# A change to a kernel

A Trainium2 kernel in raw Bass for eight cores. Each change is traced through the code before it is run; then its result is given, and at the end why.

## The inputs

From the reference program:

~~~python
kernel_name = 'mk_seq_preln_d1_jaxref_1024_0b9fb0'
def setup_inputs(seed: int = 0):
    np.random.seed(seed)
    _w = jnp.asarray
    def _L0_attn_setup():
        import jax, jax.numpy as jnp
        import numpy as np
        D_MODEL = 1024
        NUM_HEADS = 16
        HEAD_DIM = D_MODEL // NUM_HEADS
        BATCH = 4
        SEQ = 2048
        def circulant(x, c, b):
            d = c.shape[0]
            y = jnp.fft.irfft(jnp.fft.rfft(x, axis=-1) * jnp.fft.rfft(c), n=d, axis=-1)
            return y + b
        key = jax.random.key(seed)
        ks = jax.random.split(key, 9)
        scale = 1.0 / np.sqrt(D_MODEL)
        inp = {'x': jax.random.normal(ks[0], (BATCH, SEQ, D_MODEL), dtype=jnp.float32), 'wq_c': jax.random.normal(ks[1], (D_MODEL,), dtype=jnp.float32) * scale, 'wq_b': jnp.zeros((D_MODEL,), dtype=jnp.float32), 'wk_c': jax.random.normal(ks[2], (D_MODEL,), dtype=jnp.float32) * scale, 'wk_b': jnp.zeros((D_MODEL,), dtype=jnp.float32), 'wv_c': jax.random.normal(ks[3], (D_MODEL,), dtype=jnp.float32) * scale, 'wv_b': jnp.zeros((D_MODEL,), dtype=jnp.float32), 'wo_c': jax.random.normal(ks[4], (D_MODEL,), dtype=jnp.float32) * scale, 'wo_b': jnp.zeros((D_MODEL,), dtype=jnp.float32)}
        return inp
    _L0_attn_in = _L0_attn_setup()
    def _L0_ffn_setup():
        import jax, jax.numpy as jnp
        import numpy as np
        B, S, D = (1, 2048, 1024)
        E, K, F = (8, 2, 1408)
        NS = 2
        SCALE = 2.5
        def _swiglu_mlp(x, wg, wu, wd):
            return jax.nn.silu(x @ wg) * (x @ wu) @ wd
        key = jax.random.key(seed)
        ks = jax.random.split(key, 8)
        s = 0.02
        return {'hidden_states': jax.random.normal(ks[0], (B, S, D), jnp.float32), 'gate_w': jax.random.normal(ks[1], (E, D), jnp.float32) * s, 'w_gate': jax.random.normal(ks[2], (E, D, F), jnp.float32) * s, 'w_up': jax.random.normal(ks[3], (E, D, F), jnp.float32) * s, 'w_down': jax.random.normal(ks[4], (E, F, D), jnp.float32) * s, 'sw_gate': jax.random.normal(ks[5], (D, F * NS), jnp.float32) * s, 'sw_up': jax.random.normal(ks[6], (D, F * NS), jnp.float32) * s, 'sw_down': jax.random.normal(ks[7], (F * NS, D), jnp.float32) * s}
    _L0_ffn_in = _L0_ffn_setup()
    _d = {
        "L0_attn_x": _L0_attn_in["x"],
        "L0_attn_wq_c": _L0_attn_in["wq_c"],
        "L0_attn_wq_b": _L0_attn_in["wq_b"],
        "L0_attn_wk_c": _L0_attn_in["wk_c"],
        "L0_attn_wk_b": _L0_attn_in["wk_b"],
        "L0_attn_wv_c": _L0_attn_in["wv_c"],
        "L0_attn_wv_b": _L0_attn_in["wv_b"],
        "L0_attn_wo_c": _L0_attn_in["wo_c"],
        "L0_attn_wo_b": _L0_attn_in["wo_b"],
        "L0_ffn_gate_w": _L0_ffn_in["gate_w"],
        "L0_ffn_w_gate": _L0_ffn_in["w_gate"],
        "L0_ffn_w_up": _L0_ffn_in["w_up"],
        "L0_ffn_w_down": _L0_ffn_in["w_down"],
        "L0_ffn_sw_gate": _L0_ffn_in["sw_gate"],
        "L0_ffn_sw_up": _L0_ffn_in["sw_up"],
        "L0_ffn_sw_down": _L0_ffn_in["sw_down"],
    }
    _x0 = _d["L0_attn_x"]
    _d["L0_attn_x"] = jax.random.normal(jax.random.fold_in(jax.random.key(seed), 1), (4, 4096, 1024), dtype=_x0.dtype)
    del _x0
    return _d
~~~

## The kernel

This version passes the check below. Parts that the changes do not touch are left out, as marked.

~~~python
import numpy as np
from contextlib import ExitStack
import concourse.bass as bass
import concourse.mybir as mybir
from concourse.bass_utils import run_bass_kernel_spmd
F32 = mybir.dt.float32
BF16 = mybir.dt.bfloat16
I32 = mybir.dt.int32
AF = mybir.ActivationFunctionType
ALU = mybir.AluOpType
AX = mybir.AxisListType
SEQ, OWN, D = 4096, 2048, 1024
NDT = 8
NH, HD, NPAIR = 16, 64, 8
NTF, NTO = 32, 16
NCH = 4
NKC = 8
E, F, FS = 8, 1408, 2816
EPS = 1e-5
NFT, NFS = 11, 22
BLK = 256
NBLK = OWN * 2 // BLK + E - 1
NSLOT = NBLK * BLK
NPR = (NFT + 1) // 2
NPC = 2 * NDT + NFT
UA, UR = 0, 2 * NFS
UB = UR + NPR * NBLK
DA, DR = 0, 16
DB = DR + 4 * NBLK
SPC = 32
SPP = SPC * NCH
NSTEP = SPP * NPAIR
NPT = 6
NQK = NCH + NKC
NJOB = NQK + 8
NGRP = NJOB // 2
GRP_STEPS, GRP_WORK = 12, 11
def group_slots(q):
    return 2 * NDT if 2 * q < NQK else 8 * NDT
def slots_at(u):
    q, i = u // GRP_STEPS, u % GRP_STEPS
    if q >= NGRP or i >= GRP_WORK:
        return q, range(0)
    n, f = group_slots(q) // 2, (GRP_WORK + 1) // 2
    lo, hi = (0, f) if i < f else (f, GRP_WORK)
    w = [4 if (u - i + k) % SPC == 1 else 1 for k in range(lo, hi)]
    done = (0 if i < f else n)
    return q, range(done + n * sum(w[:i - lo]) // sum(w), done + n * sum(w[:i - lo + 1]) // sum(w))
def jobs_at(u):
    q, i = u // GRP_STEPS, u % GRP_STEPS
    return (2 * q, 2 * q + 1) if q < NGRP and i == GRP_WORK - 1 else ()
def oproj_job(T, dh):
    c = T // 4
    return (0, 12, 24, 32)[c] + 2 * (T % 4) + dh
def transpose_job(T):
    c = T // 4
    return (8, 20, 40, 44)[c] + T % 4
def oproj_through(at):
    return max(0, min(64, (64 * (at - 13) + 17) // 18))
def build_program():
    nc = bass.Bass("TRN2", target_bir_lowering=False)
    xf = nc.dram_tensor("xf", [SEQ, D], F32, kind="ExternalInput").ap()
    cq = nc.dram_tensor("cq", [NPAIR, 128, NDT, 128], F32, kind="ExternalInput").ap()
    ck = nc.dram_tensor("ck", [NPAIR, 128, NDT, 128], F32, kind="ExternalInput").ap()
    cv = nc.dram_tensor("cv", [NPAIR, 128, NDT, 128], F32, kind="ExternalInput").ap()
    co = nc.dram_tensor("co", [D, D], F32, kind="ExternalInput").ap()
    bT = nc.dram_tensor("bT", [128, 4 * NDT], F32, kind="ExternalInput").ap()
    bvR = nc.dram_tensor("bvR", [128, D], F32, kind="ExternalInput").ap()
    boR = nc.dram_tensor("boR", [128, D], F32, kind="ExternalInput").ap()
    gwT = nc.dram_tensor("gwT", [D, E], F32, kind="ExternalInput").ap()
    wg = nc.dram_tensor("wg", [E, D, F], F32, kind="ExternalInput").ap()
    wu = nc.dram_tensor("wu", [E, D, F], F32, kind="ExternalInput").ap()
    wd = nc.dram_tensor("wd", [E, F, D], F32, kind="ExternalInput").ap()
    sgu = nc.dram_tensor("sgu", [NFT, 128, 2, NDT, 256], F32, kind="ExternalInput").ap()
    swd = nc.dram_tensor("swd", [2, 128, NFS, 512], F32, kind="ExternalInput").ap()
    out = nc.dram_tensor("out", [OWN, D], F32, kind="ExternalOutput").ap()
    x1s = nc.dram_tensor("x1s", [NTO, 128, D], F32, kind="Internal").ap()
    wgb = nc.dram_tensor("wgb", [E * 128, NDT * F], BF16, kind="Internal").ap()
    wub = nc.dram_tensor("wub", [E * 128, NDT * F], BF16, kind="Internal").ap()
    wdb = nc.dram_tensor("wdb", [E * 128, NFT * D], BF16, kind="Internal").ap()
    xsd = nc.dram_tensor("xsd", [NSLOT, D], BF16, kind="Internal").ap()
    ysd = nc.dram_tensor("ysd", [NSLOT, D], BF16, kind="Internal").ap()
    xr = xf.rearrange("(t p) d -> t p d", p=128)
    outr = out.rearrange("(t p) d -> t p d", p=128)
    with ExitStack() as ctx:
        En = ctx.enter_context
        def sem(name):
            return En(nc.semaphore(name))
        consts = En(nc.sbuf_tensor("consts", [128, 8], F32))
        C_EPS = consts[:, 0:1]
        C_NHALF = consts[:, 1:2]
        identB = En(nc.sbuf_tensor("identB", [128, 128], BF16))
        umat = En(nc.sbuf_tensor("umat", [128, 128], BF16))
        ones = En(nc.sbuf_tensor("ones", [128, 128], BF16))
        biasT = En(nc.sbuf_tensor("biasT", [128, 4 * NDT], F32))
        bv_sb = En(nc.sbuf_tensor("bv_sb", [128, D], F32))
        gw_sb = En(nc.sbuf_tensor("gw_sb", [128, NDT, E], BF16))
        m_ssq = En(nc.sbuf_tensor("m_ssq", [128, NTF], F32))
        m_rstd = En(nc.sbuf_tensor("m_rstd", [128, NTF], F32))
        bst = En(nc.sbuf_tensor("bst", [128, NTF, 12], F32))
        m_mv = En(nc.sbuf_tensor("m_mv", [128, NTF, 2], F32))
        m_negms = En(nc.sbuf_tensor("m_negms", [128, NTF], F32))
        gs_sb = En(nc.sbuf_tensor("gs_sb", [128, 2, 512], BF16))
        tab = En(nc.sbuf_tensor("tab", [128, 441], F32))
# ... lines 105 to 109 left out
        widx = En(nc.sbuf_tensor("widx", [128, NBLK], I32))
        sloti = En(nc.sbuf_tensor("sloti", [128, 2, NTO], I32))
        rt_w1 = En(nc.sbuf_tensor("rt_w1", [128, NTO], F32))
        rt_w2 = En(nc.sbuf_tensor("rt_w2", [128, NTO], F32))
        def at(name, shape, dtype, offset):
            return nc.alloc_sbuf_tensor_at(name, shape, dtype, offset=offset)
        OUT_AT, XN_AT, S2_AT, TOP_AT = 28640, 61408, 126944, 212960
        outT = at("outT", [128, NPAIR, OWN], BF16, OUT_AT)
# ... lines 118 to 122 left out
        with ExitStack() as c1:
            cc = c1.enter_context
            psT = [cc(nc.psum_tensor(f"psT{i}", [128, D], BF16)) for i in range(2)]
        with ExitStack() as c2:
# ... lines 127 to 133 left out
            PT = at("PT", [128, NPT, 1024], BF16, S2_AT + 61440)
            osb = at("osb", [128, 2, 1024], F32, S2_AT + 73728)
            invl = at("invl", [128, 2, 512], F32, S2_AT + 81920)
            psS = [cc(nc.psum_tensor(f"psS{i}", [128, 1024], F32)) for i in range(2)]
            psO = cc(nc.psum_tensor("psO", [128, 1024], F32))
            psP = [cc(nc.psum_tensor(f"psP{i}", [128, 512], F32)) for i in range(2)]
        xn2T = at("xn2T", [128, NDT, OWN], BF16, OUT_AT)
        xn2n = at("xn2n", [128, NTO, D], BF16, XN_AT)
        co_sb = at("co_sb", [128, NDT, D], BF16, XN_AT + 32768)
        xo = [at("xo0", [128, 4, D], F32, XN_AT + 49152), at("xo1", [128, 4, D], F32, TOP_AT)]
        E_AT = XN_AT
# ... lines 145 to 149 left out
        SET_AT = [XN_AT + 32768, XN_AT + 32768 + 67584]
# ... lines 151 to 153 left out
        WS_AT = [S2_AT, SET_AT[1]]
        wS = [[at(f"wS{h}{i}", [128, 2, NDT, 256], BF16, WS_AT[h] + 8192 * i) for i in range(2)] for h in range(2)]
        WD_AT = [[SET_AT[0], S2_AT + 61440], [SET_AT[0], SET_AT[0] + 22528]]
# ... lines 157 to 162 left out
        C_AT = SET_AT[0] + 45056
# ... lines 164 to 166 left out
        R_AT = SET_AT[0] + 22528
# ... lines 168 to 184 left out
        with ExitStack() as c5:
            cc = c5.enter_context
            psGU = [cc(nc.psum_tensor(f"psGU{i}", [128, 512], F32)) for i in range(4)]
            psD = [cc(nc.psum_tensor(f"psD{i}", [128, 512], F32)) for i in range(2)]
            psX = [cc(nc.psum_tensor(f"psX{i}", [128, 512], F32)) for i in range(2)]
        psXb = [psX[i][:].bitcast(BF16) for i in range(2)]
        s_init = sem("init")
        s_const = sem("const")
        s_bias, s_gw, s_bv = sem("bias"), sem("gw"), sem("bv")
        s_xA = [sem(f"xA{i}") for i in range(8)]
        s_bn, s_mv, s_astat, s_neg = sem("bn"), sem("mv"), sem("astat"), sem("neg")
        s_xn, s_xnTp, s_xnTe = sem("xn"), sem("xnTp"), sem("xnTe")
        s_qk0, s_v0, s_qk0E, s_v0E = sem("qk0"), sem("v0"), sem("qk0E"), sem("v0E")
        s_wq = [sem(f"wq{i}") for i in range(2)]
        s_wk = [sem(f"wk{i}") for i in range(2)]
        s_wv = [sem(f"wv{i}") for i in range(2)]
        s_proj, s_projE = sem("proj"), sem("projE")
        s_qk, s_exp, s_pv = sem("qk"), sem("exp"), sem("pv")
        s_pvH, s_projH = sem("pvH"), sem("projH")
        s_cpA, s_cpB, s_rec, s_norm = sem("cpA"), sem("cpB"), sem("rec"), sem("norm")
        s_wo, s_bo, s_stg, s_z, s_tab = sem("wo"), sem("bo"), sem("stg"), sem("z"), sem("tab")
        s_xo = [sem(f"xo{i}") for i in range(2)]
        s_xb, s_job, s_jobE = sem("xb"), sem("job"), sem("jobE")
        s_x1st = [sem(f"x1st{i}") for i in range(2)]
        s_bn2, s_mv2, s_rs2, s_neg2, s_xn2 = sem("bn2"), sem("mv2"), sem("rs2"), sem("neg2"), sem("xn2")
        s_lg, s_rt, s_art, s_rk, s_M = sem("lg"), sem("rt"), sem("art"), sem("rk"), sem("M")
        s_slot, s_widx, s_sc = sem("slot"), sem("widx"), sem("sc")
        s_wS = [sem(f"wS{i}") for i in range(2)]
        s_wdS = [sem(f"wdS{i}") for i in range(2)]
        s_wgR = [sem(f"wgR{i}") for i in range(2)]
        s_wuR = [sem(f"wuR{i}") for i in range(2)]
        s_wdR = [sem(f"wdR{i}") for i in range(2)]
# ... lines 217 to 230 left out
        N_NORM = 2 * NCH * NPAIR
        def ws_level(h, q):
            return 16 * (q // 2 + 1 + h * (6 - q % 2))
        def sync_program(sp):
            for t in range(NTF):
                if t >= 8:
                    sp.wait_ge(s_xn, t - 7)
                sp.dma_start(out=xst[:, t % 8, :], in_=xr[t]).then_inc(s_xA[t % 8], 16)
            sp.wait_ge(s_proj, NJOB)
            sp.wait_ge(s_tab, 2)
            sp.dma_start(out=xsd.rearrange("(n p) d -> p n d", p=128),
                         in_=zt[:].rearrange("p (o d) -> p o d", o=1).broadcast_to([128, 2 * NBLK, D])
                         ).then_inc(s_z, 16)
            def load_xo(c):
                sp.dma_start(out=xo[c % 2][:],
                             in_=xr[4 * c:4 * c + 4].rearrange("t p d -> p t d")).then_inc(s_xo[c % 2], 16)
            sp.wait_ge(s_proj, NJOB * (NPAIR - 1))
            sp.wait_ge(s_z, 16)
            load_xo(0)
            load_xo(1)
            for T in range(NTO):
                c = T // 4
                if T % 4 == 0 and c in (1, 2):
                    sp.wait_ge(s_x1st[(c - 1) % 2], 64)
                    sp.wait_ge(s_xn2, 4 * c)
                    load_xo(c + 1)
                sp.wait_ge(s_jobE, oproj_job(T, 1) + 1)
                sp.dma_start(out=x1s[T], in_=xo[c % 2][:, T % 4, :]).then_inc(s_x1st[c % 2], 16)
            sp.wait_ge(s_x1st[0], 128)
            sp.wait_ge(s_x1st[1], 128)
            sp.wait_ge(s_xn2, NTO)
            def load_x1a(d):
                sp.dma_start(out=x1a[d % 8],
                             in_=x1s[d % 8, :, (d // 8) * 512:(d // 8 + 1) * 512]).then_inc(s_x1aL[d % 8], 16)
            def load_xs(j):
                sp.dma_start(out=xsN[j % 2][:],
                             in_=xsd[BLK * j:BLK * (j + 1), :].rearrange("(s p) d -> p s d", p=128)
                             ).then_inc(s_xs[j % 2], 16)
# ... lines 269 to 296 left out
            def load_ob(T):
                sp.dma_start(out=obuf[:, T % 3, :], in_=x1s[T]).then_inc(s_obL[T % 3], 16)
# ... lines 299 to 314 left out
        def gpsimd_program(gp):
            def load_pair(p):
                b = p % 2
                gp.dma_start(out=ckp[b][:], in_=ck[p]).then_inc(s_wk[b], 16)
                gp.dma_start(out=cvp[b][:], in_=cv[p]).then_inc(s_wv[b], 16)
                gp.dma_start(out=cqp[b][:], in_=cq[p]).then_inc(s_wq[b], 16)
# ... lines 321 to 350 left out
            def stage(i):
                e, t = i // NPC, i % NPC
                rows = slice(128 * e, 128 * (e + 1))
                if t < 2 * NDT:
                    m, t = t // NDT, t % NDT
                    gp.dma_start(out=(wgb, wub)[m][rows, t * F:(t + 1) * F],
                                 in_=(wg, wu)[m][e, 128 * t:128 * (t + 1), :]).then_inc(s_stg, 16)
                else:
                    t -= 2 * NDT
                    gp.dma_start(out=wdb[rows, t * D:(t + 1) * D],
                                 in_=wd[e, 128 * t:128 * (t + 1), :]).then_inc(s_stg, 16)
# ... lines 362 to 364 left out
            for u in range(0, SPP * (NPAIR - 1), 4):
# ... lines 366 to 371 left out
                if u % SPP == 0 and p < NPAIR:
                    if p > 2:
                        gp.wait_ge(s_proj, NJOB * (p - 2))
                    load_pair(p)
                till = NPC * E * (u + 4) // (SPP * (NPAIR - 1))
# ... lines 377 to 379 left out
            def load_ws(h, q):
                gp.dma_start(out=wS[h][q % 2][:], in_=sgu[q]).then_inc(s_wS[q % 2], 16)
            def load_wdS(h, dh):
                gp.dma_start(out=wdS[h][dh][:], in_=swd[dh]).then_inc(s_wdS[dh], 16)
            def load_wd1(i):
                dh, f = i // 4, slice((0, 6, 11, 17)[i % 4], (6, 11, 17, 22)[i % 4])
                gp.dma_start(out=wdS[1][dh][:, f, :], in_=swd[dh, :, f, :]).then_inc(s_wdS[dh], 16)
            gp.wait_ge(s_proj, NJOB * (NPAIR - 1))
            gp.wait_ge(s_projE, NJOB * (NPAIR - 1))
            gp.dma_start(out=bv_sb[:], in_=boR).then_inc(s_bo, 16)
            gp.dma_start(out=co_sb[:], in_=co.rearrange("(t p) n -> p t n", p=128)).then_inc(s_wo, 16)
            gp.wait_ge(s_pv, SPP * (NPAIR - 1))
            load_ws(0, 0)
            load_ws(0, 1)
# ... lines 394 to 400 left out
            def scatter(i):
                T, k = i // 2, i % 2
                gp.indirect_dma_start(out=xsd[:, :],
                                      out_offset=bass.IndirectOffsetOnAxis(ap=sloti[:, k, T:T + 1], axis=0),
                                      in_=xn2n[:, T, :], in_offset=None).then_inc(s_sc, 16)
            for q in range(2, NFT):
                gp.wait_ge(s_gu, 2 * (UA + 4 * (q - 1)))
                load_ws(0, q)
                if q == 3:
                    gp.wait_ge(s_job, oproj_job(NTO - 1, 1) + 1)
                    gp.wait_ge(s_x1st[0], 128)
                    gp.wait_ge(s_xn2, 12)
                    load_wdS(0, 0)
                if q == 4:
                    gp.wait_ge(s_norm, N_NORM)
                    load_wdS(0, 1)
                if q == 5:
# ... lines 418 to 423 left out
            def gather_w(dst, src, j):
                return gp.indirect_dma_start(out=dst[:], out_offset=None, in_=src[:, :],
                                             in_offset=bass.IndirectOffsetOnAxis(ap=widx[:, j:j + 1], axis=0))
# ... lines 427 to 453 left out
            for q in range(2, NFT):
                gp.wait_ge(s_gu, 2 * (UB + 4 * (q - 1)))
                load_ws(1, q)
                for n in range(2 * (q - 2), min(NTO, 2 * (q - 1))):
                    T = (n + 8) % NTO
# ... lines 459 to 468 left out
        def tensor_program(pe):
# ... lines 470 to 507 left out
            def project(p, q, m):
                n, b = group_slots(q), p % 2
                ph, i = 2 * m // n, m % (n // 2)
                if m == 0 and q == 0:
                    pe.wait_ge(s_wq[b], 16 * (p // 2 + 1))
                    pe.wait_ge(s_wk[b], 16 * (p // 2 + 1))
                    pe.wait_ge(s_wv[b], 16 * (p // 2 + 1))
                if m == 0 and (p > 1 or q):
                    pe.wait_ge(s_projE, NJOB * (p - 1) + 2 * q)
                if m == n // 2:
                    pe.wait_ge(s_projH, NGRP * (p - 1) + q + 1)
                for half in ((0, 1), (1, 0))[ph]:
                    o, j = 64 * half, 2 * q + (half ^ ph)
                    rows, pj = slice(o, o + 64), psP[half ^ ph]
                    if j < NQK:
                        w, t, dt = (cqp[b], j, i) if j < NCH else (ckp[b], j - NCH, i)
                        mm = pe.matmul(pj[:], w[rows, dt, :], xnT[rows, dt, t * 512:(t + 1) * 512],
                                       start=(ph == 0 and dt == 0), stop=(ph == 1 and dt == NDT - 1),
                                       tile_position=(o, 0))
                    else:
                        k, dt = i // NDT, i % NDT
                        kt = 4 * (j - NQK) + k
                        mm = pe.matmul(pj[:, k * 128:(k + 1) * 128], xnT[rows, dt, kt * 128:(kt + 1) * 128],
                                       cvp[b][rows, dt, :], start=(ph == 0 and i == 0),
                                       stop=(ph == 1 and i == n // 2 - 1), tile_position=(o, 0))
                    if m == n - 1:
                        mm.then_inc(s_proj, 1)
                if m == n // 2 - 1:
                    mm.then_inc(s_projH, 1)
            def scores(g):
# ... lines 538 to 542 left out
                elif u == 0:
                    pe.wait_ge(s_projE, NJOB * p)
                if g >= 2:
                    pe.wait_ge(s_exp, g - 1)
                for h in range(2):
                    rows = slice(64 * h, 64 * (h + 1))
                    mm = pe.matmul(psS[g % 2][:, h * 512:(h + 1) * 512],
                                   KTp[b][rows, kt * 128:(kt + 1) * 128],
                                   QTp[b][rows, c * 512:(c + 1) * 512],
                                   start=True, stop=True, tile_position=(64 * h, 0))
                mm.then_inc(s_qk, 1)
            def values(g, second):
                k, kt, b = g // SPC, g % SPC, (g // SPP) % 2
                if not second:
                    pe.wait_ge(s_exp, g + 1)
                    if kt == 0 and k:
                        pe.wait_ge(s_cpA, k)
                        pe.wait_ge(s_cpB, k)
                else:
                    pe.wait_ge(s_pvH, g + 1)
                for half in ((1, 0) if second else (0, 1)):
                    head = (half + second + kt) % 2
                    rows, o = slice(64 * half, 64 * half + 64), 512 * head
                    mm = pe.matmul(psO[:, o:o + 512], Vp[b][rows, kt, 64 * head:64 * head + 128],
                                   PT[rows, g % NPT, o:o + 512], start=(kt == 0 and not second),
                                   stop=(kt == SPC - 1 and second), tile_position=(64 * half, 0))
                mm.then_inc(s_pv if second else s_pvH, 1)
            def oproj(c, m):
                T, dh, dt = 4 * c + m // 16, m // 8 % 2, m % 8
                n = oproj_job(T, dh)
                if m == 0:
                    pe.wait_ge(s_norm, 2 * (NCH * (NPAIR - 1) + c + 1))
                    pe.wait_ge(s_wo, 16)
                if dt == 0:
                    if n < 2:
                        pe.wait_ge(s_projE, NJOB * (NPAIR - 1))
                    else:
                        pe.wait_ge(s_jobE, n - 1)
                mm = pe.matmul(psX[n % 2][:], outT[:, dt, T * 128:(T + 1) * 128],
                               co_sb[:, dt, dh * 512:(dh + 1) * 512],
                               start=(dt == 0), stop=(dt == NDT - 1))
                if dt == NDT - 1:
                    mm.then_inc(s_job, 1)
            def turn(T):
                n = transpose_job(T)
                pe.wait_ge(s_xn2, T + 1)
                pe.wait_ge(s_jobE, n - 1)
                for dt in range(NDT):
                    mm = pe.transpose(psXb[n % 2][:, dt * 128:(dt + 1) * 128],
                                      xn2n[:, T, dt * 128:(dt + 1) * 128], identB[:])
                mm.then_inc(s_job, 1)
            scores(0)
            scores(1)
            for g in range(NSTEP):
                p, u = g // SPP, g % SPP
                q, slots = slots_at(u)
                first = g % SPC == 1
                if g and not first:
                    values(g - 1, False)
                if g + 2 < NSTEP:
                    scores(g + 2)
                if first:
                    if p + 1 < NPAIR:
                        for m in slots[:-1]:
                            project(p + 1, q, m)
                    values(g - 1, False)
                    if p + 1 < NPAIR:
                        for m in slots[-1:]:
                            project(p + 1, q, m)
                if p + 1 < NPAIR:
                    for m in (() if first else slots):
                        project(p + 1, q, m)
                if g:
                    values(g - 1, True)
                if p + 1 == NPAIR:
                    k, at = u // SPC, u % SPC
                    if k >= 2 and at in (8, 10, 12, 13):
                        turn(4 * (k - 2) + (8, 10, 12, 13).index(at))
                    if k >= 1:
                        for m in range(oproj_through(at - 1), oproj_through(at)):
                            oproj(k - 1, m)
            values(NSTEP - 1, False)
            values(NSTEP - 1, True)
            def shared_unit(h, i):
                u, ft, ch = (UA, UB)[h] + i, i // 2, 2 * h + i % 2
                q, col = ft // 2, (ft % 2) * 128
                pg, pu = psGU[(2 * u) % 4], psGU[(2 * u + 1) % 4]
                if i % 4 == 0:
                    pe.wait_ge(s_wS[q % 2], ws_level(h, q))
                if u >= 2:
                    pe.wait_ge(s_silu, u - 1)
                for dt in range(NDT):
                    mm = pe.matmul(pg[:], wS[h][q % 2][:, 0, dt, col:col + 128],
                                   xn2T[:, dt, ch * 512:(ch + 1) * 512],
                                   start=(dt == 0), stop=(dt == NDT - 1))
                mm.then_inc(s_gu, 1)
                if u >= 2:
                    pe.wait_ge(s_prod, u - 1)
                for dt in range(NDT):
                    mm = pe.matmul(pu[:], wS[h][q % 2][:, 1, dt, col:col + 128],
                                   xn2T[:, dt, ch * 512:(ch + 1) * 512],
                                   start=(dt == 0), stop=(dt == NDT - 1))
                mm.then_inc(s_gu, 1)
            def shared_down(h, d, T, dh):
                n = (DA, DB)[h] + d
                if d == 0:
                    pe.wait_ge(s_prod, (UA, UB)[h] + 2 * NFS)
                if h and d < 2:
                    pe.wait_ge(s_ydE, 4 * NBLK - 1 + d)
                elif h or d >= 2:
                    pe.wait_ge(s_dnE, 16 * h + d - 1)
                pe.wait_ge(s_wdS[dh], 16 + 64 * h)
                for ft in range(NFS):
                    mm = pe.matmul(psD[n % 2][:], prodS[h][:, ft, T * 128:(T + 1) * 128],
                                   wdS[h][dh][:, ft, :], start=(ft == 0), stop=(ft == NFS - 1))
                mm.then_inc(s_dn, 1)
            def turn_slots(j):
                pe.wait_ge(s_xs[j % 2], 16 * (j // 2 + 1))
                for s in range(2):
                    if j:
                        pe.wait_ge(s_xsE, 2 * j - 1 + s)
                    for dt in range(NDT):
                        mm = pe.transpose(psXb[s][:, dt * 128:(dt + 1) * 128],
                                          xsN[j % 2][:, s, dt * 128:(dt + 1) * 128], identB[:])
                    mm.then_inc(s_xsP, 1)
            def routed_unit(j, i):
# ... lines 669 to 681 left out
                pe.wait_ge(s_prod, u - 1)
                for ft in range(2 * i, min(NFT, 2 * i + 2)):
                    for dt in range(NDT):
                        mm = pe.matmul(pu[:, (ft % 2) * BLK:(ft % 2 + 1) * BLK],
# ... lines 686 to 688 left out
            def routed_down(j):
# ... lines 690 to 692 left out
                for s in range(2):
                    for dh in range(2):
                        n = DR + 4 * j + 2 * s + dh
                        if n < DR + 2:
                            pe.wait_ge(s_dnE, n - 1)
                        else:
                            pe.wait_ge(s_ydE, n - DR - 1)
                        for ft in range(NFT):
                            mm = pe.matmul(psD[n % 2][:], prodR[b][:, ft, s * 128:(s + 1) * 128],
                                           wdR[b][:, ft * D + dh * 512:ft * D + (dh + 1) * 512],
                                           start=(ft == 0), stop=(ft == NFT - 1))
                        mm.then_inc(s_dn, 1)
            pe.wait_ge(s_exp, NSTEP)
            pe.wait_ge(s_jobE, 24)
            for i in range(2 * NFS):
                shared_unit(0, i)
                if i == 3:
                    for m in range(64):
                        oproj(3, m)
                if i == 9:
                    for T in range(8, NTO):
                        turn(T)
                if i == 11:
                    pe.wait_ge(s_jobE, 48)
                    pe.wait_ge(s_gw, 16)
                    for T in range(NTO):
                        for dt in range(NDT):
                            mm = pe.matmul(psX[0][:, T * E:(T + 1) * E], xn2T[:, dt, T * 128:(T + 1) * 128],
                                           gw_sb[:, dt, :], start=(dt == 0), stop=(dt == NDT - 1))
                    mm.then_inc(s_lg, 1)
                if i == 15:
                    pe.wait_ge(s_M, 1)
                    mask = rt_M[:].rearrange("p t e -> p (t e)")
                    pe.matmul(psX[0][:, 0:NTO * E], ones[:], mask, start=True, stop=True)
                    pe.matmul(psX[1][:, 0:NTO * E], umat[:], mask, start=True, stop=False)
                    for T in range(NTO - 1):
                        mm = pe.matmul(psX[1][:, (T + 1) * E:NTO * E], ones[:],
                                       rt_M[:, T:T + 1, :].broadcast_to([128, NTO - 1 - T, E]),
                                       start=False, stop=(T == NTO - 2))
# ... lines 732 to 734 left out
            for d in range(16):
                if d < 2:
                    pe.wait_ge(s_cpA, NCH * NPAIR)
                    pe.wait_ge(s_cpB, NCH * NPAIR)
                shared_down(0, d, d % 8, d // 8)
            for j in range(NBLK):
# ... lines 741 to 749 left out
        def scalar_program(act):
            act.wait_ge(s_init, 1)
            for t in range(NTF + 4):
# ... lines 753 to 765 left out
                if t >= 7 and t % 4 == 3:
                    n = (t - 7) // 4
                    if n == 0:
                        act.wait_ge(s_bias, 16)
                    i = n + min(n, NCH)
                    act.wait_ge(s_qk0, i + 1)
                    act.activation(KTp[0][:, n * 512:(n + 1) * 512], psP[i % 2][:], AF.Identity,
                                   bias=biasT[:, NDT:NDT + 1]).then_inc(s_qk0E, 1)
                if t >= 8 and t % 4 == 0 and t // 4 - 2 < NCH:
                    n = t // 4 - 2
                    act.wait_ge(s_qk0, 2 * n + 2)
                    act.activation(QTp[0][:, n * 512:(n + 1) * 512], psP[(2 * n + 1) % 2][:], AF.Identity,
                                   bias=biasT[:, 0:1]).then_inc(s_qk0E, 1)
            def rstd2(c):
                act.wait_ge(s_mv2, 4 * c + 4)
                act.activation(m_ssq[:, 4 * c:4 * c + 4], m_mv[:, 4 * c:4 * c + 4, 1], AF.Ln,
                               bias=C_EPS).then_inc(s_rs2, 1)
                act.wait_ge(s_rs2, 2 * c + 1)
                act.activation(m_rstd[:, 4 * c:4 * c + 4], m_ssq[:, 4 * c:4 * c + 4], AF.Exp,
                               scale=-0.5).then_inc(s_rs2, 1)
            for g in range(NSTEP):
                act.wait_ge(s_qk, g + 1)
                if g >= NPT:
                    act.wait_ge(s_pv, g - NPT + 1)
                act.activation(PT[:, g % NPT, :], psS[g % 2][:], AF.Exp, bias=-12.0,
                               scale=0.125).then_inc(s_exp, 1)
                if g >= NSTEP - SPP:
                    k, at = g % SPP // SPC, g % SPC
                    if k >= 2 and at == 4:
                        rstd2(k - 2)
            rstd2(2)
            def silu(u, w):
                act.wait_ge(s_gu, 2 * u + 1)
                if u >= 2:
                    act.wait_ge(s_prod, u - 1)
                act.activation(gs_sb[:, u % 2, 0:w], psGU[(2 * u) % 4][:, 0:w], AF.Silu).then_inc(s_silu, 1)
            for i in range(2 * NFS):
                silu(UA + i, 512)
                if i == 5:
                    rstd2(3)
                if i == 13:
                    act.wait_ge(s_rt, 15)
                    act.activation(rt_d[:], rt_d[:], AF.Exp).then_inc(s_art, 1)
                    act.activation(rt_e2[:], rt_e2[:], AF.Exp).then_inc(s_art, 1)
            for j in range(NBLK):
                for i in range(NPR):
                    silu(UR + NPR * j + i, BLK * min(2, NFT - 2 * i))
                for s in range(2):
                    if j == 0 and s == 0:
                        for r in range(4, 8):
                            act.wait_ge(s_x1aS[r], 32)
                    if j:
                        act.wait_ge(s_ys[s], 16 * j)
                    for dh in range(2):
                        n = DR + 4 * j + 2 * s + dh
                        act.wait_ge(s_dn, n + 1)
# ... lines 822 to 825 left out
        def vector_program(dve):
            def stats(t):
                dve.wait_ge(s_xA[t % 8], 16 * (t // 8 + 1))
                dve.bn_stats(bst[:, t, 0:6], xst[:, t % 8, 0:512])
                dve.bn_stats(bst[:, t, 6:12], xst[:, t % 8, 512:1024]).then_inc(s_bn, 1)
            def v_out(b, p, kt, pv):
                v = Vp[b][:, kt:kt + 4, :].rearrange("p k (a b) -> p k a b", b=64)[:, :, 0:3:2, :]
                y, bb = bass.broadcast_tensor_aps(
                    pv.rearrange("p (k a b) -> p k a b", k=4, b=64),
                    bv_sb[:, p * 128:(p + 1) * 128].rearrange("p (k a b) -> p k a b", k=1, b=64))
                return dve.tensor_tensor(v, y, bb, ALU.add)
# ... lines 837 to 860 left out
            def project_out(p, j):
                b, pj = p % 2, psP[j % 2]
                dve.wait_ge(s_proj, NJOB * (p - 1) + j // 2 * 2 + 2)
                if j < NCH:
                    if j == 0 and p >= 2:
                        dve.wait_ge(s_qk, SPP * (p - 1))
                    dve.tensor_scalar(QTp[b][:, j * 512:(j + 1) * 512], pj[:],
                                      biasT[:, p:p + 1], None, ALU.add).then_inc(s_projE, 1)
                elif j < NQK:
                    n = j - NCH
                    dve.tensor_scalar(KTp[b][:, n * 512:(n + 1) * 512], pj[:],
                                      biasT[:, NDT + p:NDT + p + 1], None, ALU.add).then_inc(s_projE, 1)
                else:
                    kt = 4 * (j - NQK)
                    if j == NQK and p >= 2:
                        dve.wait_ge(s_pv, SPP * (p - 1))
                    v_out(b, p, kt, pj[:]).then_inc(s_projE, 1)
            def copy_out(k):
                if k >= 2:
                    dve.wait_ge(s_norm, 2 * (k - 1))
                dve.wait_ge(s_pv, SPC * (k + 1))
                dve.tensor_copy(osb[:, k % 2, 0:512], psO[:, 0:512]).then_inc(s_cpA, 1)
                dve.tensor_copy(osb[:, k % 2, 512:1024], psO[:, 512:1024]).then_inc(s_cpB, 1)
            def invert(k, h, i):
                o, d = slice(64 * h, 64 * h + 64), slice(64 - 64 * h, 128 - 64 * h)
                if k >= 2:
                    dve.wait_ge(s_norm, 2 * (k - 1))
                dve.wait_ge(s_cpB if h else s_cpA, k + 1)
                dve.reciprocal(invl[o, k % 2, 128 * i:128 * (i + 1)],
                               osb[d, k % 2, h * 512 + 128 * i:h * 512 + 128 * (i + 1)]).then_inc(s_rec, 1)
            def normalize(k, h):
                o, q = slice(64 * h, 64 * h + 64), slice((k % NCH) * 512, (k % NCH + 1) * 512)
                dve.wait_ge(s_rec, 8 * k + 4 * h + 4)
                dve.tensor_tensor(outT[o, k // NCH, q], osb[o, k % 2, h * 512:(h + 1) * 512],
                                  invl[o, k % 2, :], ALU.mult).then_inc(s_norm, 1)
            def oproj_out(T, dh):
                n, c = oproj_job(T, dh), T // 4
                xt = xo[c % 2][:, T % 4, dh * 512:(dh + 1) * 512]
                if dh == 0:
                    dve.wait_ge(s_xb, T + 1)
                dve.wait_ge(s_job, n + 1)
                dve.tensor_tensor(xt, xt, psX[n % 2][:], ALU.add).then_inc(s_jobE, 1)
                dve.wait_ge(s_jobE, n + 1)
                dve.bn_stats(bst[:, T, 6 * dh:6 * dh + 6], xt).then_inc(s_bn2, 1)
                if dh:
                    dve.wait_ge(s_bn2, 2 * T + 2)
                    dve.bn_aggr(m_mv[:, T, :], bst[:, T, :]).then_inc(s_mv2, 1)
            def norm2(T):
                c = T // 4
                if T % 4 == 0:
                    f = slice(4 * c, 4 * c + 4)
                    dve.wait_ge(s_rs2, 2 * c + 2)
                    dve.scalar_tensor_tensor(m_negms[:, f], m_mv[:, f, 0], -1.0, m_rstd[:, f],
                                             ALU.mult, ALU.mult).then_inc(s_neg2, 1)
                    dve.wait_ge(s_neg2, c + 1)
                dve.tensor_scalar(xn2n[:, T, :], xo[c % 2][:, T % 4, :], m_rstd[:, T:T + 1],
                                  m_negms[:, T:T + 1], ALU.mult, ALU.add).then_inc(s_xn2, 1)
            def turn_out(T):
                n = transpose_job(T)
                dve.wait_ge(s_job, n + 1)
                dve.tensor_copy(xn2T[:, :, T * 128:(T + 1) * 128],
                                psXb[n % 2].rearrange("p (dt c2) -> p dt c2", c2=128)).then_inc(s_jobE, 1)
            def shared_prod(h, i):
                u, ft, cols = (UA, UB)[h] + i, i // 2, slice((i % 2) * 512, (i % 2 + 1) * 512)
                dve.wait_ge(s_gu, 2 * u + 2)
                dve.wait_ge(s_silu, u + 1)
                dve.tensor_tensor(prodS[h][:, ft, cols], psGU[(2 * u + 1) % 4][:], gs_sb[:, u % 2, :],
                                  ALU.mult).then_inc(s_prod, 1)
            def routed_prod(j, i):
                u, w = UR + NPR * j + i, BLK * min(2, NFT - 2 * i)
                if i == 0 and j == 1:
                    for r in range(4, 8):
                        dve.wait_ge(s_x1aS[r], 32)
                if i == 0 and j >= 2:
                    dve.wait_ge(s_dn, DR + 4 * (j - 1))
                dve.wait_ge(s_gu, 2 * u + 2)
                dve.wait_ge(s_silu, u + 1)
                p2 = prodR[j % 2][:].rearrange("p f s -> p (f s)")
                dve.tensor_tensor(p2[:, 512 * i:512 * i + w], psGU[(2 * u + 1) % 4][:, 0:w],
                                  gs_sb[:, u % 2, 0:w], ALU.mult).then_inc(s_prod, 1)
            def turn_slots_out(j):
                for s in range(2):
                    if j >= 2 and s == 0:
                        dve.wait_ge(s_gu, 2 * (UR + NPR * (j - 1)))
                    dve.wait_ge(s_xsP, 2 * j + s + 1)
                    dve.tensor_copy(xsT[j % 2][:, :, s * 128:(s + 1) * 128],
                                    psXb[s].rearrange("p (dt c2) -> p dt c2", c2=128)).then_inc(s_xsE, 1)
            def combine(n):
                T = (n + 8) % NTO
# ... lines 950 to 961 left out
            def per_tile(v):
                return v.rearrange("p (t o) -> p t o", o=1).broadcast_to([128, NTO, E])
            def route_top2():
                dve.wait_ge(s_tab, 2)
                dve.wait_ge(s_x1st[0], 128)
                dve.wait_ge(s_lg, 1)
                dve.tensor_copy(rt_lg[:].rearrange("p t e -> p (t e)"), psX[0][:, 0:NTO * E]).then_inc(s_rt, 1)
                dve.wait_ge(s_rt, 1)
                dve.reduce_max(rt_m1[:], rt_lg[:], axis=AX.X).then_inc(s_rt, 1)
# ... lines 971 to 995 left out
                dve.wait_ge(s_rt, 14)
                dve.tensor_scalar(t_low, t_low, 0.0, None, ALU.is_gt).then_inc(s_rt, 1)
            def route_slots():
                dve.wait_ge(s_rk, 1)
# ... lines 1000 to 1012 left out
                dve.tensor_tensor(rt_be[:], rt_bb[:], rt_nb[:], ALU.add).then_inc(s_rt, 1)
                dve.tensor_scalar(rt_off[:], rt_bb[:], float(BLK), None, ALU.mult).then_inc(s_rt, 1)
                dve.wait_ge(s_rt, 22)
                dve.tensor_tensor(rt_sl[:], psX[1][:, 0:NTO * E].rearrange("p (t e) -> p t e", e=E),
# ... lines 1017 to 1031 left out
                dve.wait_ge(s_rt, 29)
                dve.tensor_scalar(rt_eb[:], rt_eb[:], float(E - 1), 128.0, ALU.min, ALU.mult).then_inc(s_rt, 1)
                dve.wait_ge(s_rt, 30)
                dve.tensor_scalar(widx[:], rt_eb[:], t_pcol, None, ALU.add).then_inc(s_widx, 1)
                dve.wait_ge(s_art, 2)
                dve.reduce_sum(rt_z[:], rt_d[:], axis=AX.X).then_inc(s_rt, 1)
                dve.wait_ge(s_rt, 31)
                dve.scalar_tensor_tensor(rt_w1[:], rt_z[:], 1e-20, rt_e2[:], ALU.mult,
                                         ALU.add).then_inc(s_rt, 1)
                dve.wait_ge(s_rt, 32)
                dve.tensor_scalar(rt_w1[:], rt_w1[:], 1.0, None, ALU.add).then_inc(s_rt, 1)
                dve.wait_ge(s_rt, 33)
                dve.reciprocal(rt_w1[:], rt_w1[:]).then_inc(s_rt, 1)
                dve.wait_ge(s_rt, 34)
                dve.tensor_scalar(rt_w1[:], rt_w1[:], 2.5, None, ALU.mult).then_inc(s_rt, 1)
                dve.wait_ge(s_rt, 35)
                dve.tensor_tensor(rt_w2[:], rt_e2[:], rt_w1[:], ALU.mult).then_inc(s_rt, 1)
                dve.wait_ge(s_rt, 36)
            dve.wait_ge(s_bias, 16)
            dve.wait_ge(s_const, 3)
            for g in range(NSTEP + 16):
                p, u, k, at = g // SPP, g % SPP, g // SPC - 1, g % SPC
                if k >= 0 and at == 0:
                    copy_out(k)
                if p + 1 < NPAIR:
                    for j in jobs_at(u):
                        project_out(p + 1, j)
                if k >= 0 and 2 <= at < 10:
                    invert(k, (at - 2) // 4, (at - 2) % 4)
                if k >= 0 and at in (7, 11):
                    normalize(k, 0 if at == 7 else 1)
                if NSTEP - SPP <= g < NSTEP:
                    c = u // SPC
                    if c >= 2 and at in (5, 6, 7, 9):
                        norm2(4 * (c - 2) + (5, 6, 7, 9).index(at))
                    if c >= 2 and at in (8, 10, 12, 13):
                        turn_out(4 * (c - 2) + (8, 10, 12, 13).index(at))
                    if c >= 1:
                        for m in range(oproj_through(at - 1) // 8, oproj_through(at) // 8):
                            oproj_out(4 * (c - 1) + m // 2, m % 2)
                if g >= NSTEP:
                    if at == 4:
                        shared_prod(0, 0)
                    if at == 9:
                        shared_prod(0, 1)
                    if at in (11, 12, 13, 14):
                        norm2(8 + at - 11)
                    if at == 12:
                        shared_prod(0, 2)
                    if at == 14:
                        shared_prod(0, 3)
            for T in range(12, NTO):
                oproj_out(T, 0)
                oproj_out(T, 1)
            for i in range(4, 2 * NFS):
                shared_prod(0, i)
                if i == 5:
                    for T in range(12, NTO):
                        norm2(T)
                if i == 9:
                    for T in range(8, NTO):
                        turn_out(T)
                if i == 11:
                    route_top2()
# ... lines 1096 to 1125 left out
def _circulant(c):
    c = np.asarray(c, np.float32)
    idx = (np.arange(D)[None, :] - np.arange(D)[:, None]) % D
    return np.ascontiguousarray(c[idx])
def _pairs(w):
    return np.ascontiguousarray(w.reshape(NDT, 128, NPAIR, 128).transpose(2, 1, 0, 3))
def _biasT(b):
    return np.ascontiguousarray(np.asarray(b, np.float32).reshape(NDT, 128).T)
# ... lines 1134 to 1160 left out
    for core in range(8):
# ... lines 1162 to 1169 left out
def kernel(**inputs):
    nc = build_program()
    in_maps = make_inputs(inputs)
    res = run_bass_kernel_spmd(nc, in_maps, core_ids=list(range(8)))
    y = np.empty((4, SEQ, D), np.float32)
    for core in range(8):
        b, h = core // 2, core % 2
        y[b, h * OWN:(h + 1) * OWN] = res.results[core]["out"]
    return y
~~~

## The check

Each version is built for the chip and then run in the instruction-level simulator with its race detector on. The run must end, and the outputs must be finite and agree with the reference within bounds. A version can fail by a data race, a semaphore race, a deadlock, NaN or inf, wrong values, a read of memory that it has not written, or a refusal by the build. The simulator fills memory that was never written with NaN and refuses most reads of bytes that still belong to an earlier tile.

## Change 1, to the kernel above

~~~diff
--- before.py
+++ after.py
@@ -50,13 +50,21 @@
     q, i = u // GRP_STEPS, u % GRP_STEPS
     return (2 * q, 2 * q + 1) if q < NGRP and i == GRP_WORK - 1 else ()
 def oproj_job(T, dh):
-    c = T // 4
-    return (0, 12, 24, 32)[c] + 2 * (T % 4) + dh
+    return 2 * T + dh + (8 if T >= 8 else 0)
 def transpose_job(T):
-    c = T // 4
-    return (8, 20, 40, 44)[c] + T % 4
-def oproj_through(at):
-    return max(0, min(64, (64 * (at - 13) + 17) // 18))
+    return 16 + T if T < 8 else 32 + T
+OPJ_AT, TURN_AT = SPC + 12, 3 * SPC + 12
+def oproj_slots(u):
+    w = u - OPJ_AT
+    if not 0 <= w < 64:
+        return 0, ()
+    i = w % 8
+    return w // 8, range(2 * i, 2 * i + 2) if i < 4 else range(*((8, 11), (11, 14), (14, 16), (0, 0))[i - 4])
+def turn_at(u):
+    w = u - TURN_AT
+    if w < 8:
+        return w // 2 if w >= 0 and w % 2 == 0 else None
+    return 4 + (w - 9) // 2 if w < 17 and w % 2 else None
 def build_program():
     nc = bass.Bass("TRN2", target_bir_lowering=False)
     xf = nc.dram_tensor("xf", [SEQ, D], F32, kind="ExternalInput").ap()
@@ -201,6 +209,7 @@
         s_proj, s_projE = sem("proj"), sem("projE")
         s_qk, s_exp, s_pv = sem("qk"), sem("exp"), sem("pv")
         s_pvH, s_projH = sem("pvH"), sem("projH")
+        s_opH = sem("opH")
         s_cpA, s_cpB, s_rec, s_norm = sem("cpA"), sem("cpB"), sem("rec"), sem("norm")
         s_wo, s_bo, s_stg, s_z, s_tab = sem("wo"), sem("bo"), sem("stg"), sem("z"), sem("tab")
         s_xo = [sem(f"xo{i}") for i in range(2)]
@@ -567,6 +576,26 @@
                                    PT[rows, g % NPT, o:o + 512], start=(kt == 0 and not second),
                                    stop=(kt == SPC - 1 and second), tile_position=(64 * half, 0))
                 mm.then_inc(s_pv if second else s_pvH, 1)
+            def oproj_pair(T, m):
+                ph, dt = m // 8, m % 8
+                if m == 0 and T % 4 == 0:
+                    pe.wait_ge(s_norm, 2 * (NCH * (NPAIR - 1) + T // 4 + 1))
+                    pe.wait_ge(s_wo, 16)
+                if m == 0 and T:
+                    pe.wait_ge(s_jobE, 2 * T)
+                elif m == 0:
+                    pe.wait_ge(s_projE, NJOB * (NPAIR - 1))
+                if m == 8:
+                    pe.wait_ge(s_opH, T + 1)
+                for half in ((0, 1), (1, 0))[ph]:
+                    dh, rows = half ^ ph, slice(64 * half, 64 * half + 64)
+                    mm = pe.matmul(psX[dh][:], outT[rows, dt, T * 128:(T + 1) * 128],
+                                   co_sb[rows, dt, dh * 512:(dh + 1) * 512],
+                                   start=(m == 0), stop=(m == 15), tile_position=(64 * half, 0))
+                    if m == 15:
+                        mm.then_inc(s_job, 1)
+                if m == 7:
+                    mm.then_inc(s_opH, 1)
             def oproj(c, m):
                 T, dh, dt = 4 * c + m // 16, m // 8 % 2, m % 8
                 n = oproj_job(T, dh)
@@ -574,10 +603,7 @@
                     pe.wait_ge(s_norm, 2 * (NCH * (NPAIR - 1) + c + 1))
                     pe.wait_ge(s_wo, 16)
                 if dt == 0:
-                    if n < 2:
-                        pe.wait_ge(s_projE, NJOB * (NPAIR - 1))
-                    else:
-                        pe.wait_ge(s_jobE, n - 1)
+                    pe.wait_ge(s_jobE, n - 1)
                 mm = pe.matmul(psX[n % 2][:], outT[:, dt, T * 128:(T + 1) * 128],
                                co_sb[:, dt, dh * 512:(dh + 1) * 512],
                                start=(dt == 0), stop=(dt == NDT - 1))
@@ -612,21 +638,22 @@
                 if p + 1 < NPAIR:
                     for m in (() if first else slots):
                         project(p + 1, q, m)
+                else:
+                    T, slots = oproj_slots(u)
+                    for m in slots:
+                        oproj_pair(T, m)
                 if g:
                     values(g - 1, True)
-                if p + 1 == NPAIR:
-                    k, at = u // SPC, u % SPC
-                    if k >= 2 and at in (8, 10, 12, 13):
-                        turn(4 * (k - 2) + (8, 10, 12, 13).index(at))
-                    if k >= 1:
-                        for m in range(oproj_through(at - 1), oproj_through(at)):
-                            oproj(k - 1, m)
+                if p + 1 == NPAIR and turn_at(u) is not None:
+                    turn(turn_at(u))
             values(NSTEP - 1, False)
             values(NSTEP - 1, True)
             def shared_unit(h, i):
                 u, ft, ch = (UA, UB)[h] + i, i // 2, 2 * h + i % 2
                 q, col = ft // 2, (ft % 2) * 128
                 pg, pu = psGU[(2 * u) % 4], psGU[(2 * u + 1) % 4]
+                if h == 0 and i < 2:
+                    pe.wait_ge(s_jobE, 24)
                 if i % 4 == 0:
                     pe.wait_ge(s_wS[q % 2], ws_level(h, q))
                 if u >= 2:
@@ -703,7 +730,8 @@
                                            start=(ft == 0), stop=(ft == NFT - 1))
                         mm.then_inc(s_dn, 1)
             pe.wait_ge(s_exp, NSTEP)
-            pe.wait_ge(s_jobE, 24)
+            for m in range(64):
+                oproj(2, m)
             for i in range(2 * NFS):
                 shared_unit(0, i)
                 if i == 3:
@@ -789,10 +817,8 @@
                     act.wait_ge(s_pv, g - NPT + 1)
                 act.activation(PT[:, g % NPT, :], psS[g % 2][:], AF.Exp, bias=-12.0,
                                scale=0.125).then_inc(s_exp, 1)
-                if g >= NSTEP - SPP:
-                    k, at = g % SPP // SPC, g % SPC
-                    if k >= 2 and at == 4:
-                        rstd2(k - 2)
+                if g - (NSTEP - SPP) in (OPJ_AT + 36, OPJ_AT + 68):
+                    rstd2((g - (NSTEP - SPP) - OPJ_AT - 36) // 32)
             rstd2(2)
             def silu(u, w):
                 act.wait_ge(s_gu, 2 * u + 1)
@@ -898,7 +924,7 @@
                 xt = xo[c % 2][:, T % 4, dh * 512:(dh + 1) * 512]
                 if dh == 0:
                     dve.wait_ge(s_xb, T + 1)
-                dve.wait_ge(s_job, n + 1)
+                dve.wait_ge(s_job, 2 * T + 2 if T < 8 else n + 1)
                 dve.tensor_tensor(xt, xt, psX[n % 2][:], ALU.add).then_inc(s_jobE, 1)
                 dve.wait_ge(s_jobE, n + 1)
                 dve.bn_stats(bst[:, T, 6 * dh:6 * dh + 6], xt).then_inc(s_bn2, 1)
@@ -1049,7 +1075,7 @@
                 dve.wait_ge(s_rt, 36)
             dve.wait_ge(s_bias, 16)
             dve.wait_ge(s_const, 3)
-            for g in range(NSTEP + 16):
+            for g in range(NSTEP):
                 p, u, k, at = g // SPP, g % SPP, g // SPC - 1, g % SPC
                 if k >= 0 and at == 0:
                     copy_out(k)
@@ -1060,26 +1086,31 @@
                     invert(k, (at - 2) // 4, (at - 2) % 4)
                 if k >= 0 and at in (7, 11):
                     normalize(k, 0 if at == 7 else 1)
-                if NSTEP - SPP <= g < NSTEP:
-                    c = u // SPC
-                    if c >= 2 and at in (5, 6, 7, 9):
-                        norm2(4 * (c - 2) + (5, 6, 7, 9).index(at))
-                    if c >= 2 and at in (8, 10, 12, 13):
-                        turn_out(4 * (c - 2) + (8, 10, 12, 13).index(at))
-                    if c >= 1:
-                        for m in range(oproj_through(at - 1) // 8, oproj_through(at) // 8):
-                            oproj_out(4 * (c - 1) + m // 2, m % 2)
-                if g >= NSTEP:
-                    if at == 4:
-                        shared_prod(0, 0)
-                    if at == 9:
-                        shared_prod(0, 1)
-                    if at in (11, 12, 13, 14):
-                        norm2(8 + at - 11)
-                    if at == 12:
-                        shared_prod(0, 2)
-                    if at == 14:
-                        shared_prod(0, 3)
+                if p + 1 == NPAIR:
+                    w = u - OPJ_AT
+                    if 0 <= w < 64 and w % 8 == 6:
+                        oproj_out(w // 8, 0)
+                        oproj_out(w // 8, 1)
+                    for c in range(2):
+                        if 0 <= w - 38 - 32 * c < 4:
+                            norm2(4 * c + w - 38 - 32 * c)
+                    if turn_at(u) is not None:
+                        turn_out(turn_at(u))
+            last = NCH * NPAIR - 1
+            copy_out(last)
+            for i in range(8):
+                invert(last, i // 4, i % 4)
+                oproj_out(8 + i // 2, i % 2)
+            normalize(last, 0)
+            normalize(last, 1)
+            shared_prod(0, 0)
+            shared_prod(0, 1)
+            norm2(8)
+            norm2(9)
+            shared_prod(0, 2)
+            norm2(10)
+            norm2(11)
+            shared_prod(0, 3)
             for T in range(12, NTO):
                 oproj_out(T, 0)
                 oproj_out(T, 1)
~~~

### Trace

1. Hunks in order.
   - `oproj_job` and `transpose_job` are renumbered; `oproj_through` gives way to `OPJ_AT`, `TURN_AT`, `oproj_slots` and `turn_at`.
   - Semaphore `s_opH` is new.
   - `oproj_pair` is new: 64-row tiles into `psX[0]` and `psX[1]`.
   - `oproj` loses its `n < 2` branch.
   - The PE loop runs pairs between the two `values` halves, and `turn` at the end of the step.
   - `shared_unit` gains a `s_jobE` 24 wait for its first two units; the wait before the loop gives way to `oproj(2, m)`.
   - ACT moves `rstd2(0)` and `rstd2(1)`.
   - `oproj_out` waits `2 * T + 2` for T < 8.
   - The DVE loop ends at `NSTEP`; the tail is written out.

2. Job numbers. `oproj_job` gives 0..15 for T 0..7 and 24..39 for T 8..15 (T=8: 16+8=24; T=15, dh=1: 39). `transpose_job` gives 16..23 and 40..47. PE order is pairs, turns 0..7, `oproj(2)`, `oproj(3)`, turns 8..15: 0..47 in sequence. DVE order is `oproj_out` 0..7, `turn_out` 0..7, `oproj_out` 8..11 and 12..15, `turn_out` 8..15: the same sequence. A wait of `s_jobE` on n+1 therefore means job n.

3. Slots. `OPJ_AT` = 44, `TURN_AT` = 108. For u=44, w=0: T=0, m 0,1. Then 2,3; 4,5; 6,7; 8..10; 11..13; 14,15; and an empty slot. All sixteen m are covered. Middle trip u=76: w=32, T=4, m 0,1. Last working trip u=106: w=62, T=7, m 14,15. `turn_at` gives T 0..3 at u=108, 110, 112, 114, and T 4..7 at 117, 119, 121, 123. All lie below 128, and w=8 gives None.

4. Do two row tiles of `oproj_pair` write one bank together? In phase 0, half 0 goes to `psX[0]` and half 1 to `psX[1]`. In phase 1, half 1 goes to `psX[0]` and half 0 to `psX[1]`. The Trainium skill's PSUM page says different row tiles may not access one bank at once, and that software must order them. `if m == 8: pe.wait_ge(s_opH, T + 1)` does so: `s_opH` rises on the last matmul of m=7, once per T. The tensor engine page says matmuls complete in program order, so the half 0 matmul ahead of it is also finished.

5. Accumulation. `start=(m == 0)` fires once per bank, in phase 0; phase 1 adds on all 128 output partitions. Each bank gets rows 0-63 and 64-127 of all eight dt, once each. Operands `outT[rows, dt, ...]` (64 by 128) and `co_sb[rows, dt, ...]` (64 by 512) share start partition 64*half, which agrees with `tile_position=(64 * half, 0)`. The output is 512 fp32, one bank.

6. Reuse of the banks. By the allocation order of c2 and c5, `psX` takes the banks of `psP`. T=0 waits `s_projE` at `NJOB * (NPAIR - 1)`, so the last projections have been read. For T>0, `s_jobE` 2T means both banks of T-1 were read. `s_job` rises twice at m=15, and `oproj_out` waits `2T+2`, so it starts only after both banks are complete. `turn(0)`, n=16, waits 15, which covers job 14 on bank 0; `turn(1)` waits 16, covering job 15. `oproj` n=24 waits 23, covering job 22. Each next user of a bank comes after its reader.

7. Is `outT` ready, and not destroyed early? T=0 at u=44 waits `s_norm` 58: `normalize(28, ·)` runs in DVE steps u=39 and 43. T=4 at u=76 waits 60, from u=71 and 75. `oproj(2)` waits 62, from u=103 and 107. `xn2T` shares `OUT_AT` with `outT` in the same layout, so `turn_out(T)` overwrites token columns of T. Its job follows the pair's job for that T on PE, and DVE waits `s_job` n+1. `normalize(31, ·)` writes columns from 1536, which turns 0..7 never touch.

8. Norm chain. `bn_aggr` for T=3 is at w=30 (u=74); ACT calls `rstd2(0)` at g offset 80 and waits `s_mv2` 4. `norm2(0..3)` is at u=82..85, waiting `s_rs2` 2. T=7 aggregates at u=106; `rstd2(1)` is at 112 with index (112-80)//32=1; `norm2(4..7)` is at u=114..117. `turn(4)` on PE at u=117 waits `s_xn2` 5, which DVE reaches at u=114. No requirement points from an earlier step to a later one.

9. `xo` reloads. Sync loads chunk 2 after `s_x1st[0]` 64 and `s_xn2` 4, and chunk 3 after `s_x1st[1]` 64 and `s_xn2` 8. Stores wait `oproj_job(T, 1) + 1` in the new numbering: 2 for T=0, 26 for T=8. Thus a reload follows both the store and `norm2` of the old tiles. The increments of `s_xb` are in lines left out; nothing is assumed beyond their count per T.

10. Could ACT or DVE hold PE in a cycle within the loop? At offset 80 ACT waits for DVE u=74, which needs PE step 74; that step needs `scores(g+2)` with `s_exp` at 75, already issued. At offset 112 it needs PE 106 and `s_exp` 107, also issued. DVE at w%8==6 waits for PE in the same step, and PE needs that result two steps later.

11. Tail. PE runs `values(NSTEP - 1)`, waits `s_exp` NSTEP (the `psS` banks become `psGU`), then runs `oproj(2)` jobs 24..31. DVE does `copy_out(31)` (`s_pv` 1024), alternates `invert` with `oproj_out(8..11)`, then normalizes. `normalize` waits `s_rec` 252 and 256, the counts after four and eight inverts. ACT `rstd2(2)` waits `s_mv2` 12, which DVE gives before `shared_prod(0, 0)`. That product needs `silu(0)`, which follows `rstd2(2)`: no cycle.

12. Tail continued. Unit 2 needs `s_silu` 1 and `s_prod` 1; unit 3 needs 2 and 2; DVE makes these before `shared_prod(0, 2)` and `(0, 3)`. `norm2(8)` waits `s_rs2` 6. `oproj(3)` waits `s_norm` 64, which precedes the first product; its first job, 32, waits `s_jobE` 31. The removed wait's duty, `xn2T` columns 0..1023 ready, is taken by `s_jobE` 24 in the first units: jobs 0..23 include `turn_out(7)`.

13. Later users. The gpsimd `s_job` wait still evaluates to 40, after the last read of `co_sb`; `s_xn2` 12 and `s_x1st[0]` 128 still guard `xo0`. It comes after `s_gu` 16 (unit 7), and units to 7 need only `wS` 0 and 1. The router's `s_jobE` 48 equals the job total. `osb` and `invl` are released by `N_NORM`=64, reached in the new tail.

14. Weighing. No fault is found in the printed lines. The riskiest new access is the second row tile adding into a bank that the first has just written; `pe.wait_ge(s_opH, T + 1)` closes it. The reordered tail was the next risk, and its waits run forward. The remaining doubt is in left-out lines, such as the `s_xb` adds. The forecast is a pass.

Verdict before the run: it passes the check (chance of passing: 90 in 100).

### Result

The version passed the check. It also gave the right result on a Trainium2 chip.

## Why change 1 passed

A near version failed with a data race:

~~~text
RaceCondition: Single-core race (core 0)
READ(m_ssq) without proper synchronization with prior op WRITE(m_ssq) which is Activation instruction #1120, but this READ is only synchronized with Activation instructions through #1117.
Prior Instruction I-27935 : ACT Activation out=[dt.float32@m_ssq_set:[[32, 128], [1, 4]]] in=[dt.float32@m_mv_set+1:[[64, 128], [2, 4]], dt.float32@consts_set:[[8, 128], [1, 1]], 1, 0] func=ActivationFunctionType.Ln  update:S[rs2]++1
Current Instruction I-27937 : ACT Activation out=[dt.float32@m_rstd_set:[[32, 128], [1, 4]]] in=[dt.float32@m_ssq_set:[[32, 128], [1, 4]], 0, -0.5, 0] func=ActivationFunctionType.Exp  update:S[rs2]++1
~~~

From that version to this one:

~~~diff
--- before.py
+++ after.py
@@ -819,5 +819,5 @@
                                scale=0.125).then_inc(s_exp, 1)
                 if g - (NSTEP - SPP) in (OPJ_AT + 36, OPJ_AT + 68):
-                    rstd2((g - (NSTEP - SPP) - OPJ_AT) // 36 - 1)
+                    rstd2((g - (NSTEP - SPP) - OPJ_AT - 36) // 32)
             rstd2(2)
             def silu(u, w):
~~~

The change moves both in-loop `rstd2` calls to computed slots and derives `c` from the slot. `OPJ_AT` is 44, so the offsets are 80 and 112. `rstd2((g - (NSTEP - SPP) - OPJ_AT - 36) // 32)` gives 0 and 1, so every wait on `s_rs2` inside `rstd2` asks for a count that only its own Ln can complete: 1, 3, then 5 in `rstd2(2)` and 7 in `rstd2(3)`.

The near version's `(g - (NSTEP - SPP) - OPJ_AT) // 36 - 1` gives 36 // 36 - 1 = 0 and 68 // 36 - 1 = 0. On the second call `s_rs2` already stands at 2, so `act.wait_ge(s_rs2, 2 * c + 1)` asks for 1 and orders nothing against the new Ln. The Exp I-27937 then reads `m_ssq` behind the Ln I-27935. The Ln's operand `m_mv_set+1` carries no offset for a second group, so c = 0. Of the two calls with c = 0 this is the second, because at the first call `s_rs2` starts at 0 and only that call's own Ln can meet the wait for 1.

The rule that decides is the message's: same-engine issue order does not synchronize the read.

The other risk, two row tiles adding into one `psX` bank, is closed by `pe.wait_ge(s_opH, T + 1)`. A Trainium skill page, on PSUM, leaves that ordering to software.

The trace in hindsight. The forecast was right. Step 8 decided the place that the near version broke: it computed "(112-80)//32=1" and matched `norm2` to its `s_rs2` count, though it did not spell out the wait between Ln and Exp inside `rstd2`. Steps 4 and 6 close the bank risks. The job numbers, slots, `s_norm` levels 58, 60, 62 and 64, and the tail counts recount correctly. One clause is false: step 12 says that DVE makes the `s_silu` counts, but `silu` in `scalar_program` raises them; the order that it concludes still holds. Step 9 left the `s_xb` adds open because their lines are left out, and step 14 kept that doubt; the passing run settles it for the simulator, and the right result on a chip was seen as well.

To carry over. When a call moves to a computed slot and its index is derived from that slot, evaluate the index at every slot, and check that each cumulative semaphore wait using it cannot already be met by an earlier call, even on one engine.
